# A change to a kernel

A Trainium2 kernel in raw Bass for eight cores. Each change is traced through the code before it is run; then its result is given, and at the end why.

## The inputs

From the reference program:

~~~python
kernel_name = 'mk_cond_seq_d2_seqx_r2_253ef5'
~~~

The reference program's inputs, by name, type and shape, before any split over the cores:

~~~text
x: float32 [4, 1024, 512]
itok_B_34_63: int32 [4]
fside_Bx16xSxS_0: float32 [4, 16, 1024, 1024]
condB_theta: float32 [4]
condB_phi: float32 [4]
mask_Bx1xSxS_bk0: bool [4, 1, 1024, 1024]
L0_cond_W_ada: float32 [512, 1024]
L0_cond_b_ada: float32 [1024]
L0_cond_Wq: float32 [512, 512]
L0_cond_bq: float32 [512]
L0_cond_Wk: float32 [512, 512]
L0_cond_bk: float32 [512]
L0_cond_Wv: float32 [512, 512]
L0_cond_bv: float32 [512]
L0_cond_Wo: float32 [512, 512]
L0_cond_bo: float32 [512]
L0_cond_W1: float32 [512, 2048]
L0_cond_b1: float32 [2048]
L0_cond_W2: float32 [2048, 512]
L0_cond_b2: float32 [512]
L0_cond_g2: float32 [512]
L0_cond_beta2: float32 [512]
~~~

## The kernel

This version passes the check below. Parts that the changes do not touch are left out, as marked.

~~~python
import math
import numpy as np
import concourse.bass as bass
from concourse import mybir
from concourse.alu_op_type import AluOpType as ALU
ACT = mybir.ActivationFunctionType
F32 = mybir.dt.float32
F32R = mybir.dt.float32r
BF16 = mybir.dt.bfloat16
U8 = mybir.dt.uint8
I32 = mybir.dt.int32
CORES = 8
P = 128
B, S, D, H, F = 4, 1024, 512, 16, 2048
SHARE = CORES // B
OWN = S // SHARE
CH = 512
NC = S // CH
DH = D // H
KT = D // P
FT = F // P
GH = P // DH
NG = H // GH
NT = OWN // P
NK = S // P
UNITS = NG * NT
STEPS = UNITS * GH
HALVES = 2 * UNITS
HALF = D // 2
TERMS = 3
RING = 13
PROJ = 1 + NC
PROJ_MM = TERMS * KT
EPS = 1e-5
MASKED = -1e30
RESCALE = 4000.0
TWO_PI = 2.0 * math.pi
SIN_MAX = 3.1415925
ROUND = 1.5 * 2.0 ** 23
GELU = 1.702
# ... lines 41 to 46 stand in the diff
PARAMS = (("freq", HALF // P), ("turns", 2), ("b_ada", 2 * KT), ("bq", NG), ("bk", NG), ("b1", FT), ("g2", KT), ("beta2", KT))
SPLIT = ((0, 0), (0, 1), (1, 0))
def wait_if(eng, sem, value):
    if value > 0:
        eng.wait_ge(sem, value)
class Memory:
    def __init__(self, nc):
        self.nc, self.at = nc, 0
        self.base = -(-nc.sbuf_base // 64) * 64
    def room(self, nbytes):
        start, self.at = self.at, self.at + -(-nbytes // 32) * 32
# ... lines 58 to 63 left out
def build_program(nc, io):
    mem = Memory(nc)
    new, put = mem.new, mem.put
    ident = new("ident", [P, P])
    identr = new("identr", [P, P], F32R)
    small = {n: new(n, s, d) for n, s, d in (
        ("tok_i", [P, 1], I32), ("tim", [P, 1], F32), ("quo", [P, 1], F32), ("rem", [P, 1], F32),
        ("quo_hi", [P, 1], F32R), ("ang", [P, 2, 4], F32), ("turn", [P, 2, 4], F32), ("trig", [P, 2, 4], F32),
        ("scale1", [P, KT], F32), ("shift", [P, KT], F32),
        ("params", [P, io["params"].shape[1]], F32), ("bqs", [P, NG], F32), ("b1s", [P, FT], F32), ("nsin", [P, 2], F32),
# ... lines 74 to 88 stand in the diff
        at += width
    freq, turns, bada, bq, bk, b1, g2, beta2 = (params[n] for n, _ in PARAMS)
    at_x = [mem.room(16 * KB) for _ in range(2)]
# ... lines 92 to 98 left out
    wqk = [put(at_wqk + p * 4 * KB, f"wqk{p}", [P, 2, KT, P], F32R) for p in range(2)]
    wqk_raw = put(at_wraw, "wqk_raw", [P, 2, KT, P])
# ... lines 101 to 103 left out
    maskneg = put(at_mask, "maskneg", [P, NT, S], BF16)
    ctx = [put(at_c + p * 8 * KB, f"ctx{p}", [P, NG, OWN], F32R) for p in range(2)]
# ... lines 106 to 109 left out
    mask8 = put(at_q + 4 * KB, "mask8", [P, NT, S], U8)
# ... lines 111 to 114 left out
    bo, b2 = (put(at_wraw + i * 2 * KB, n, [P, D]) for i, n in enumerate(("bo", "b2")))
    x2 = put(at_mask, "x2", [P, NT, D])
    hn = put(at_stage, "hn", [P, D])
    hfull = put(at_stage + 2 * KB, "hfull", [P, KT, P])
    hT = [put(at_probT + p * 8 * KB, f"hT{p}", [P, KT, OWN], F32R) for p in range(2)]
    w_raw = [put(at_x[1] + r * 4 * KB, f"w_raw{r}", [P, 2, D]) for r in range(WRING)]
    w_part = [[put(a + p * 4 * KB, f"w_part{r}_{p}", [P, 2, D], F32R) for p in range(2)]
# ... lines 122 to 126 left out
    ps_s = [nc.alloc_psum_tensor(f"ps_s{j}", [P, CH], F32) for j in range(GH)]
    ps_pT = [nc.alloc_psum_tensor(f"ps_pT{r}", [P, CH], F32) for r in range(2)]
    ps_x, ps_ctx = (nc.alloc_psum_tensor(n, [P, CH], F32) for n in ("ps_x", "ps_ctx"))
    ps_o = [ps_x, ps_x, ps_pT[0], ps_x]
    ps_u = [ps_pT[1], ps_ctx, ps_pT[0], ps_x]
    sem = nc.alloc_semaphore
    cond_loaded, bv_loaded, wv_loaded, mask_loaded = (sem(n) for n in ("cond_loaded", "bv_loaded", "wv_loaded", "mask_loaded"))
# ... lines 134 to 137 left out
    w_loaded = [sem(f"w_loaded{r}") for r in range(WRING)]
    out_stored = sem("out_stored")
    ident_step, cond_step, ang_ready, sin_done, cexp_done, silu_done = (sem(n) for n in (
        "ident_step", "cond_step", "ang_ready", "sin_done", "cexp_done", "silu_done"))
    eps_set, mom_done, std_done, nmr_done, ln_step, xn_own, xn_other = (sem(n) for n in (
        "eps_set", "mom_done", "std_done", "nmr_done", "ln_step", "xn_own", "xn_other"))
    ada_mm, ada_copied, ada_turned, ada_done, bqs_done = (sem(n) for n in ("ada_mm", "ada_copied", "ada_turned", "ada_done", "bqs_done"))
    xT_ready, xfull_done, x_hi, x_lo = (sem(n) for n in ("xT_ready", "xfull_done", "x_hi", "x_lo"))
    wv_hi, wv_lo, v_mm, v_done = (sem(n) for n in ("wv_hi", "wv_lo", "v_mm", "v_done"))
    wq_hi, wk_hi, wq_lo, wk_lo = (sem(n) for n in ("wq_hi", "wk_hi", "wq_lo", "wk_lo"))
    proj_mm, proj_hi, proj_lo = (sem(n) for n in ("proj_mm", "proj_hi", "proj_lo"))
    mask_done, mask_added, qk_done, half_done, max_done, exp_done = (sem(n) for n in (
# ... lines 150 to 161 stand in the diff
    SC = 1.0 / math.sqrt(DH)
    EARLY = [("proj", 0), ("proj", 1), ("v", 0), ("v", 1), ("v", 2), ("v", 3), ("proj", 2)]
    TURN_AT = 4
# ... lines 165 to 178 stand in the diff
        lo, hi = (i * KT * D // WO_PIECES // 2 * 2, (i + 1) * KT * D // WO_PIECES // 2 * 2)
        return x[:].rearrange("p k n -> p (k n)")[:, lo:hi]
    def part_of(n, p):
        a, i = divmod(n, PROJ)
        return qp[a % 2][p][:] if i == 0 else kp[a % 2][p][:, (i - 1) * CH:i * CH]
    def bias_of(n):
        a, i = divmod(n, PROJ)
        return bqs[:, a:a + 1] if i == 0 else bk[:, a:a + 1]
    def proj_bank(n):
        return early_bank[("proj", n)][:] if n < PROJ else ps_x[:]
    def turned_unit(g):
        w = g // 2 - 1
        return w if 0 <= w < UNITS else None
    def weighted_unit(g):
# ... lines 193 to 203 stand in the diff
        def _(sp):
            def load_x(i):
                c, r = divmod(i, NK // 4)
                sp.dma_start(xin[c][:, 2 * r:2 * r + 2, :], io["x"][:, 2 * i:2 * i + 2, :]).then_inc(x_loaded[i], 16)
            def load_wqk(a):
                if a:
                    sp.wait_ge(wq_lo, a)
                    sp.wait_ge(wk_lo, a)
                sp.dma_start(wqk_raw[:], io["wqk"][a]).then_inc(wqk_loaded, 16)
            def load_bias(s):
                un, j = divmod(s, GH)
                a, t = divmod(un, NT)
                if s >= RING:
                    sp.wait_ge(pT_ready, 2 * (s - RING + 1))
                sp.dma_start(row[s % RING][:], io["bias"][a * GH + j, t * P:(t + 1) * P, :]).then_inc(bias_loaded[s % RING], 16)
            def load_w(f):
                r = f % WRING
                if f >= WRING:
                    sp.wait_ge(w_lo, f - WRING + 1)
                elif r < 2:
                    sp.wait_ge(proj_mm, NG * PROJ)
# ... lines 225 to 230 stand in the diff
                sp.dma_start(ada[:, kt], io["W_ada"][kt * P:(kt + 1) * P, :]).then_inc(ada_loaded[kt], 16)
            load_wqk(0)
            load_x(2)
            load_x(3)
            sp.dma_start(wv_raw[:], io["Wv"]).then_inc(wv_loaded, 16)
            sp.dma_start(mask8[:], io["mask"]).then_inc(mask_loaded, 16)
            sp.dma_start(bv[:], io["bv"].partition_broadcast(P)).then_inc(bv_loaded, 16)
            for s in range(GH):
                load_bias(s)
            load_wqk(1)
            for s in range(GH, RING):
                load_bias(s)
            for g in range(HALVES):
                w = turned_unit(g)
                if w is not None:
                    for s in range(GH * w + 2 * (g % 2), GH * w + 2 * (g % 2) + 2):
                        if s + RING < STEPS:
# ... lines 248 to 254 stand in the diff
                    for dst, n in ((bo, "bo"), (b2, "b2")):
                        sp.dma_start(dst[:], io[n].partition_broadcast(P)).then_inc(rows_loaded, 16)
                    load_w(0)
                    load_w(1)
            for f in range(2, FT):
                load_w(f)
            for t in range(NT):
                sp.wait_ge(out_done, t + 1)
                sp.dma_start(io["out"][t * P:(t + 1) * P, :], out_sb[:, t, :]).then_inc(out_stored, 16)
            sp.wait_ge(out_stored, 16 * NT)
        @block.gpsimd
        def _(pool):
            pool.memset(ident[:], 0.0).then_inc(ident_step, 1)
            pool.wait_ge(ident_step, 1)
            pool.affine_select(out=ident[:], in_=ident[:], compare_op=ALU.not_equal, fill=1.0, base=0,
# ... lines 270 to 278 stand in the diff
            def low_context(w):
# ... lines 280 to 286 stand in the diff
                pool.tensor_tensor(w_part[r][1][:], w_raw[r][:], w_part[r][0][:].bitcast(F32), ALU.subtract).then_inc(w_lo, 1)
# ... lines 288 to 325 stand in the diff
                a, i = divmod(n, PROJ)
                c = max(i - 1, 0)
                if lo == 0:
                    pe.wait_ge(wk_lo if i else wq_lo, a + 1)
                todo = [(kt, x, y) for kt in range(KT) for x, y in SPLIT]
                for m in range(lo, hi):
                    kt, x, y = todo[m]
                    if n < PROJ and m % TERMS == 0:
# ... lines 334 to 346 left out
            def turn_x(c, lo, hi):
                for kt in range(lo, hi):
                    if c:
                        pe.wait_ge(xfull_done, kt + 1)
                    for r in range(NK // 2):
                        if kt == 0:
                            pe.wait_ge(xn_other if c else xn_own, r + 1)
                        tr = pe.transpose(ps_s[kt][:, r * P:(r + 1) * P], xin[c][:, r, kt * P:(kt + 1) * P], ident[:])
                    tr.then_inc(xT_ready, 1)
            def scores(g):
                un, half = divmod(g, 2)
# ... lines 358 to 365 left out
                for n, (x, y) in enumerate(SPLIT):
                    for j in range(GH):
                        rows = slice(j * DH, (j + 1) * DH)
                        mm = pe.matmul(ps_s[j][:], qp[a % 2][x][rows, qcols], kp[a % 2][y][rows, kcols], start=(n == 0), stop=(n == TERMS - 1))
                mm.then_inc(qk_done, 1)
            def turn(s):
                pe.wait_ge(exp_done, s + 1)
                for half in range(2):
                    wait_if(pe, pT_out[half], s)
                    for m in range(NK // 2):
                        kt = half * (NK // 2) + m
# ... lines 377 to 393 stand in the diff
                    for j in range(GH):
                        cols = slice((a * GH + j) * DH, (a * GH + j + 1) * DH)
                        mm = pe.matmul(ps_ctx[j * DH:(j + 1) * DH, 0:P], vst[:, kt, cols], probT[w % 2][:, j, kt, :],
                                       start=(kt == 0), stop=(kt == NK - 1))
                if NK - 1 in tiles:
                    mm.then_inc(pv_done, 1)
            def output(t):
                if t == 0:
                    pe.wait_ge(proj_lo, PROJ * NG)
                elif t == 2:
                    for half in range(2):
                        pe.wait_ge(pT_out[half], STEPS)
                else:
                    pe.wait_ge(x2_done, t - (t > 2))
                for kt in range(KT):
                    for part in range(2):
                        pe.matmul(ps_o[t][:, kt * P:(kt + 1) * P], xT[0][part][:, kt, t * P:(t + 1) * P], identr[:],
                                  start=(kt == 0 and part == 0), stop=False, skip_group_check=True)
                pe.wait_ge(wo_lo, WO_PIECES)
                pe.wait_ge(c_lo, FIRST_O + t + 1)
                for kt in range(KT):
                    for x, y in SPLIT:
                        mm = pe.matmul(ps_o[t][:], ctx[x][:, kt, t * P:(t + 1) * P], wo[y][:, kt, :], start=False,
                                       stop=(kt == KT - 1 and x == 1), skip_group_check=True)
                mm.then_inc(o_mm, 1)
            def turn_h(t):
                pe.wait_ge(hn_done, t + 1)
                pe.wait_ge(max_done, STEPS)
                for kt in range(KT):
                    tr = pe.transpose(ps_s[t][:, kt * P:(kt + 1) * P], hn[:, kt * P:(kt + 1) * P], ident[:])
                tr.then_inc(hT_ready, 1)
# ... lines 425 to 439 left out
            for m in range(2):
                tr = pe.transpose(ps_ctx[:, m * P:(m + 1) * P], ada_row[:, m * P:(m + 1) * P], ident[:])
# ... lines 442 to 454 left out
            pe.wait_ge(v_done, 2)
            values_of(3)
            pe.wait_ge(v_done, 3)
            project(2, 0, PROJ_MM)
            for g in range(HALVES + 2):
                w1, w2 = turned_unit(g), weighted_unit(g)
                half = g % 2
                if g < HALVES:
                    scores(g)
                for i in V_AT.get(g, ()):
                    if i == 5:
                        pe.wait_ge(proj_lo, PROJ)
                    else:
                        pe.wait_ge(v_done, {4: 4, 6: 5, 7: 6}[i])
# ... lines 469 to 476 stand in the diff
                        if n == PROJ:
# ... lines 478 to 491 stand in the diff
                    pe.wait_ge(w_lo, f + 1)
                    wait_if(pe, u_done, f - len(ps_u) + 1)
                if lo == 0 and f < len(ps_u):
                    pe.wait_ge(*((pT_out[1], STEPS), (cn_done, UNITS), (x2_done, NT - 1), (x2_done, NT))[f])
                pe.wait_ge(h_lo, hi)
                for kt in range(KT):
                    for x, y in SPLIT:
                        mm = pe.matmul(ps_u[f % len(ps_u)][:, cols], w_part[r][x][:, 0, kt * P:(kt + 1) * P], hT[y][:, kt, cols],
                                       start=(kt == 0 and x + y == 0), stop=(kt == KT - 1 and x == 1))
                if hi == NT:
                    mm.then_inc(u_mm, 1)
            def second(f, t):
                if t == 0:
                    pe.wait_ge(u_lo, f + 1)
                for x, y in SPLIT:
                    mm = pe.matmul(ps_s[t][:], u[f % NU][x][:, t * P:(t + 1) * P], w_part[f % WRING][y][:, 1, :],
                                   start=(f == 0 and x + y == 0), stop=(f == FT - 1 and x == 1))
# ... lines 509 to 523 stand in the diff
                elif f < FT:
                    hidden(f, 0, NT)
                if LAG <= f < FT + LAG - 2:
                    for t in range(NT):
                        second(f - LAG, t)
            for t in range(NT):
                for f in range(FT - 2, FT):
                    second(f, t)
        def copy_out(eng, do, s, half):
            un, j = divmod(s, GH)
# ... lines 534 to 538 left out
        def _(dve):
# ... lines 540 to 581 left out
            def normalise_x(i):
# ... lines 583 to 591 left out
                for k in range(2):
                    m = 2 * i + k
                    dve.tensor_scalar(xin[c][:, 2 * r + k, :], xin[c][:, 2 * r + k, :], mom[:, m, 0:1], rstd[:, m:m + 1],
                                      ALU.subtract, ALU.mult).then_inc(xn_own, 1)
            def parts_own(kt):
# ... lines 597 to 599 left out
                dve.tensor_tensor(xT[0][1][:, kt, :], xfull[kt % 2][:], xT[0][0][:, kt, :].bitcast(F32), ALU.subtract).then_inc(x_lo, 1)
            def low_other(kt):
                dve.wait_ge(x_hi, KT + kt + 1)
                dve.tensor_tensor(xT[1][1][:, kt, :], ps_s[kt][:], xT[1][0][:, kt, :].bitcast(F32), ALU.subtract).then_inc(x_lo, 1)
            def low_wq(a):
                dve.wait_ge(wq_hi, a + 1)
# ... lines 606 to 611 stand in the diff
                                         op0=ALU.add, op1=ALU.subtract).then_inc(proj_lo, 1)
            def add_bv(i):
                dve.wait_ge(v_mm, i + 1)
                if i == 0:
                    dve.wait_ge(bv_loaded, 16)
                dve.tensor_tensor(vst[:, i, :], early_bank[("v", i)][:], bv[:], ALU.add).then_inc(v_done, 1)
            stats_x(0)
            dve.wait_ge(cexp_done, 1)
            dve.tensor_scalar(turn_[:], turn_[:], 1.0, None, ALU.add).then_inc(silu_done, 1)
# ... lines 621 to 631 left out
            dve.tensor_scalar(bqs[:], bq, SC, None, ALU.mult).then_inc(bqs_done, 1)
# ... lines 633 to 635 left out
            ada_out = ps_ctx[:, 0:2 * P].rearrange("p (m j r) -> p j m r", m=2, r=ADA_W)[:, :, :, 0]
            def pairs(x):
                return x.rearrange("p (j m) -> p j m", m=2)
            dve.scalar_tensor_tensor(out=pairs(scale1[:]), in0=ada_out[:, 0:2], scalar=1.0, in1=pairs(bada[:, 0:KT]),
                                     op0=ALU.add, op1=ALU.add)
            dve.tensor_tensor(pairs(shift[:]), ada_out[:, 2:4], pairs(bada[:, KT:2 * KT]), ALU.add).then_inc(ada_done, 1)
# ... lines 642 to 649 stand in the diff
            normalise_x(2)
            normalise_x(3)
            low_proj(1)
# ... lines 653 to 655 left out
            for kt in range(1, KT):
                low_other(kt)
            add_bv(2)
# ... lines 659 to 664 stand in the diff
                keys = slice(half * CH, (half + 1) * CH)
                dve.wait_ge(qk_done, g + 1)
                if half == 0:
                    dve.wait_ge(mask_added, s + 1)
                    dve.tensor_tensor_reduce(row[s % RING][:, keys], ps_s[j][:], row[s % RING][:, keys], -1.0, 3.0e38, ALU.add,
                                             ALU.min, half_max[:, j:j + 1]).then_inc(half_done, 1)
                else:
                    dve.wait_ge(half_done, s + 1)
                    dve.tensor_tensor_reduce(row[s % RING][:, keys], ps_s[j][:], row[s % RING][:, keys], -1.0, half_max[:, j:j + 1], ALU.add,
                                             ALU.min, negmax[:, s:s + 1]).then_inc(max_done, 1)
# ... lines 675 to 688 stand in the diff
            lns2 = [0]
            def ln2_link(ins):
                lns2[0] += 1
                ins.then_inc(ln2_step, 1)
                dve.wait_ge(ln2_step, lns2[0])
            def residual(t):
# ... lines 695 to 701 stand in the diff
            def normalise_h(t):
                dve.wait_ge(std2_done, t + 1)
                ln2_link(dve.reciprocal(rstd2[:, t:t + 1], rstd2[:, t:t + 1]))
                wait_if(dve, hT_ready, t)
                dve.tensor_scalar(hn[:], x2[:, t, :], mom2[:, t, 0:1], rstd2[:, t:t + 1], ALU.subtract, ALU.mult).then_inc(hn_done, 1)
            def low_h(t):
                dve.wait_ge(h_hi, t + 1)
                cols = slice(t * P, (t + 1) * P)
                dve.tensor_tensor(hT[1][:, :, cols], hfull[:], hT[0][:, :, cols].bitcast(F32), ALU.subtract).then_inc(h_lo, 1)
# ... lines 711 to 716 stand in the diff
                if g == 1:
# ... lines 718 to 725 stand in the diff
                    out_of(GH * w1 + 2 * half, 1)
                    if half == 1:
                        inverse(w1)
                softmax_in(g, 2)
# ... lines 730 to 761 stand in the diff
                return dve.scalar_tensor_tensor(out=ov[:, :, m, e], in0=yv[:, :, m, 1 - e], scalar=sn,
                                                in1=ov[:, :, m, e], op0=ALU.mult, op1=ALU.add)
            def rotate_residual(t):
                dve.wait_ge(cos_done, t + 1)
                dve.wait_ge(nsin_done, 1)
                yv, ov = (x[:, t, :].rearrange("p (g m e) -> p g m e", m=2, e=2) for x in (x2, out_sb))
# ... lines 768 to 771 left out
            for f in range(FT):
                if f in ROTATE_AT:
                    rotate_residual(ROTATE_AT.index(f))
                dve.wait_ge(sig_done, f + 1)
                wait_if(dve, u_lo, f - 1)
                dve.scalar_tensor_tensor(out=uf[f % 2][:], in0=ps_u[f % len(ps_u)][:], scalar=b1[:, f:f + 1], in1=sig[f % 2][:],
# ... lines 778 to 783 stand in the diff
                yv = ps_s[t][:].rearrange("p (g m e) -> p g m e", m=2, e=2)
                ov = out_sb[:, t, :].rearrange("p (g m e) -> p g m e", m=2, e=2)
                for m in range(2):
                    dve.scalar_tensor_tensor(out=ov[:, :, m, :], in0=yv[:, :, m, :], scalar=trig[:, 1, 2 + m:3 + m],
                                             in1=ov[:, :, m, :], op0=ALU.mult, op1=ALU.add).then_inc(y_done, 1)
# ... lines 789 to 791 left out
                        last = add_sine(t, yv, ov, m, e)
                last.then_inc(out_done, 1)
            for t in range(NT):
# ... lines 795 to 802 stand in the diff
            def high_wq(a):
                act.wait_ge(wqk_loaded, 16 * (a + 1))
                wait_if(act, proj_mm, PROJ * (a - 1) + 1 if a else 0)
                act.activation(wqk[0][:, 0], wqk_raw[:, 0], ACT.Copy, scale=SC).then_inc(wq_hi, 1)
            def high_wk(a):
                act.wait_ge(wqk_loaded, 16 * (a + 1))
                wait_if(act, proj_mm, PROJ * a)
                act.copy(wqk[0][:, 1], wqk_raw[:, 1]).then_inc(wk_hi, 1)
            def high_proj(n):
# ... lines 812 to 822 stand in the diff
                               scale=rstd[:, m:m + 1], bias=nmr[:, m:m + 1]).then_inc(xn_other, 1)
            def full_own(kt):
                act.wait_ge(xT_ready, kt + 1)
                wait_if(act, x_lo, kt - 1)
                act.activation(xfull[kt % 2][:], ps_s[kt][:], ACT.Identity, scale=scale1[:, kt:kt + 1], bias=shift[:, kt:kt + 1]
# ... lines 828 to 846 left out
            high_proj(0)
            act.wait_ge(wv_loaded, 16)
            for kt in range(KT):
                act.copy(wv[0][:, kt], wv_raw[:, kt]).then_inc(wv_hi, 1)
            root_x(2)
            root_x(3)
# ... lines 853 to 861 stand in the diff
                un, j = divmod(s, GH)
                act.wait_ge(max_done, s + 1)
                if j == 0:
                    wait_if(act, rinv_done, un - 1)
                act.activation(row[s % RING][:], row[s % RING][:], ACT.Exp, scale=-1.0, bias=negmax[:, s:s + 1],
                               accum_out=rowsum[:, un % 2, j:j + 1]).then_inc(exp_done, 1)
            def out_of(s):
# ... lines 869 to 888 stand in the diff
                act.wait_ge(proj_mm, NG * PROJ)
                act.copy(wo_piece(wo[0], i), wo_piece(wo_raw, i)).then_inc(wo_hi, 1)
            def split_w(f):
                r = f % WRING
                act.wait_ge(w_loaded[r], 16 * (f // WRING + 1))
                if f >= WRING:
                    act.wait_ge(y_mm, NT * (f - WRING + 1))
                elif r < 2:
                    act.wait_ge(qk_done, HALVES)
                else:
                    act.wait_ge(pv_done, UNITS)
                act.copy(w_part[r][0][:], w_raw[r][:]).then_inc(w_hi, 1)
            def root_h(t):
                act.wait_ge(mom2_done, t + 1)
                act.activation(rstd2[:, t:t + 1], mom2[:, t, 1:2], ACT.Sqrt, bias=eps[:, 0:1]).then_inc(std2_done, 1)
            def affine_h(t):
                act.wait_ge(hT_ready, t + 1)
                wait_if(act, h_lo, t)
                for kt in range(KT):
                    aff = act.activation(hfull[:, kt, :], ps_s[t][:, kt * P:(kt + 1) * P], ACT.Identity,
# ... lines 909 to 943 stand in the diff
                    high_wk(WK_AT[g])
                if 0 <= g - WO_AT < WO_PIECES:
# ... lines 946 to 977 stand in the diff
                act.wait_ge(pv_done, UNITS)
                for m in range(2):
                    mul = act.activation(out_sb[:, t, :].rearrange("p (g m e) -> p g m e", m=2, e=2)[:, :, m, :],
                                         x2[:, t, :].rearrange("p (g m e) -> p g m e", m=2, e=2)[:, :, m, :], ACT.Copy,
                                         scale=trig[:, 1, 2 + m:3 + m])
                mul.then_inc(cos_done, 1)
            for f in range(FT):
# ... lines 985 to 994 left out
def kernel(**inputs):
# ... lines 996 to 1011 left out
    def core(c):
        b, h = divmod(c, SHARE)
        rows = slice(h * OWN, (h + 1) * OWN)
        def params(b):
# ... lines 1016 to 1024 left out
    io = {n: nc.dram_tensor(f"in_{n}", a.shape, mybir.dt.from_np(a.dtype), kind="ExternalInput").ap() for n, a in arrays[0].items()}
    io["out"] = nc.dram_tensor("out", [OWN, D], F32, kind="ExternalOutput").ap()
# ... lines 1027 to 1033 left out
~~~

## The check

Each version is built for the chip and then run in the instruction-level simulator with its race detector on. The run must end, and the outputs must be finite and agree with the reference within bounds. A version can fail by a data race, a semaphore race, a deadlock, NaN or inf, wrong values, a read of memory that it has not written, or a refusal by the build. The simulator fills memory that was never written with NaN and refuses most reads of bytes that still belong to an earlier tile. The race detector takes semaphore waits and drains, with what follows from them, as order. Queue order serves between TensorE's matmuls and transposes, except in the row-tile case below; on another engine it does not order a compute instruction's write after an earlier compute instruction's read, whatever the distance. It also counts as data races, when nothing orders them, two engines on one PSUM bank and 32-partition quadrant, reads included; two matmuls from different row tiles of one tiling mode into one bank and quadrant; and two Pool instructions in which different Q7 cores both read or both write the same 16 partitions, the cores being counted from each operand's start partition. A wait on an engine's compute instruction covers its earlier compute instructions. Most reads of SBUF or PSUM bytes last written under another tensor's name are refused, padding included.

## Change 1, to the kernel above

~~~diff
--- before.py
+++ after.py
@@ -41,6 +41,7 @@
 LAG = 2
 NU = 4
 WRING = 4
+NCN = 4
 ADA_W = DH
 WARM_X, WARM_PROJ = 43, 10
 KB = 1024
@@ -74,15 +75,15 @@
         ("stats", [P, NK, 6], F32), ("mom", [P, NK, 2], F32), ("rstd", [P, NK], F32), ("nmr", [P, NK], F32),
         ("stats2", [P, NT, 6], F32), ("mom2", [P, NT, 2], F32), ("rstd2", [P, NT], F32),
         ("negmax", [P, STEPS], F32), ("half_max", [P, GH], F32), ("rowsum", [P, 2, GH], F32), ("rinv", [P, 2, GH], F32),
-        ("eps", [P, 1], F32), ("rb", [P, P], F32), ("rbT", [P, P], F32), ("cn", [P, 2, P], F32),
+        ("eps", [P, 1], F32), ("poison", [P, NT], F32), ("cn", [P, NCN, P], F32),
         ("silu", [P, KT, ADA_W], F32), ("ada_row", [P, 2 * P], F32))}
     tok_i, tim, quo, rem, quo_hi, ang, turn_, trig = (small[n] for n in (
         "tok_i", "tim", "quo", "rem", "quo_hi", "ang", "turn", "trig"))
     scale1, shift, bqs, b1s, nsin, stats, mom, rstd, nmr = (small[n] for n in (
         "scale1", "shift", "bqs", "b1s", "nsin", "stats", "mom", "rstd", "nmr"))
     stats2, mom2, rstd2, silu, ada_row = (small[n] for n in ("stats2", "mom2", "rstd2", "silu", "ada_row"))
-    eps, negmax, half_max, rowsum, rinv, rb, rbT, cn = (small[n] for n in (
-        "eps", "negmax", "half_max", "rowsum", "rinv", "rb", "rbT", "cn"))
+    eps, negmax, half_max, rowsum, rinv, poison, cn = (small[n] for n in (
+        "eps", "negmax", "half_max", "rowsum", "rinv", "poison", "cn"))
     params, at = {}, 0
     for n, width in PARAMS:
         params[n] = small["params"][:, at:at + width]
@@ -150,12 +151,11 @@
         "mask_done", "mask_added", "qk_done", "half_done", "max_done", "exp_done"))
     pT_ready = sem("pT_ready")
     pT_out = [sem(f"pT_out{h}") for h in range(2)]
-    sum_checked = sem("sum_checked")
-    rinv_done, rb_done, rb_turned, rbT_out, pv_done, cn_done, c_hi, c_lo = (sem(n) for n in (
-        "rinv_done", "rb_done", "rb_turned", "rbT_out", "pv_done", "cn_done", "c_hi", "c_lo"))
+    rinv_done, rb_turned, pv_done, cn_done, c_hi, c_lo, poison_done = (sem(n) for n in (
+        "rinv_done", "rb_turned", "pv_done", "cn_done", "c_hi", "c_lo", "poison_done"))
     wo_hi, wo_lo, o_mm, x2_done, ln2_step, mom2_done, std2_done, hn_done = (sem(n) for n in (
         "wo_hi", "wo_lo", "o_mm", "x2_done", "ln2_step", "mom2_done", "std2_done", "hn_done"))
-    hT_ready, h_aff, h_hi, h_lo = (sem(n) for n in ("hT_ready", "h_aff", "h_hi", "h_lo"))
+    hT_ready, h_aff, h_late, h_hi, h_lo = (sem(n) for n in ("hT_ready", "h_aff", "h_late", "h_hi", "h_lo"))
     w_hi, w_lo, u_mm, sig_done, u_done, u_hi, u_lo = (sem(n) for n in ("w_hi", "w_lo", "u_mm", "sig_done", "u_done", "u_hi", "u_lo"))
     b1s_done, nsin_done, x2b_done, y_mm, y_done, cos_done, rot_done, out_done = (sem(n) for n in (
         "b1s_done", "nsin_done", "x2b_done", "y_mm", "y_done", "cos_done", "rot_done", "out_done"))
@@ -165,14 +165,15 @@
     V_AT = {0: (4, 5), 1: (6, 7)}
     early_bank = {("proj", 0): ps_x, ("proj", 1): ps_ctx, ("v", 0): ps_x, ("v", 1): ps_ctx, ("v", 2): ps_x,
                   ("v", 3): ps_ctx, ("proj", 2): ps_x, ("v", 4): ps_ctx, ("v", 5): ps_x, ("v", 6): ps_ctx, ("v", 7): ps_x}
-    PROJ_AT = {2: (3, 0, 12), 3: (4, 0, 12), 4: (5, 0, 6), 5: (5, 6, 12)}
+    PROJ_AT = {2: (3, 0, 12), 3: (4, 0, 6), 4: (4, 6, 12), 5: (5, 0, 6), 6: (5, 6, 12)}
     for a, first in ((2, 7), (3, 15)):
         for i, (start, n) in enumerate(((first, 2), (first + 2, 3), (first + 5, 3))):
             for k in range(n):
                 PROJ_AT[start + k] = (PROJ * a + i, k * PROJ_MM // n, (k + 1) * PROJ_MM // n)
     WQ_AT, WK_AT = {4: 2, 12: 3}, {6: 2, 15: 3}
-    WO_AT, WO_PIECES = 24, 6
+    WO_AT, WO_PIECES = 26, 6
     FIRST_O = UNITS - NT
+    OUTPUT_AT = {2 * FIRST_O + 6: 0, 2 * FIRST_O + 8: 1}
     def on_act(s, half):
         return half == 0 or s % GH == 1
     def wo_piece(x, i):
@@ -193,11 +194,12 @@
         w = g // 2 - 2
         return w if 0 <= w < UNITS else None
     def finished_unit(g):
-        w = g // 2 - 3
-        return w if g % 2 == 0 and 0 <= w < UNITS else None
+        w = (g - 5) // 2
+        return w if g % 2 == 1 and 0 <= w < UNITS else None
+    C_LAG = 6
     AHEAD = WRING - LAG + 1
     ROTATE_AT = range(4, 4 + 2 * NT, 2)
-    EARLY_U, EARLY_T = 2, 2
+    EARLY_T = 2
     block = nc.Block()
     with block:
         @block.sync
@@ -225,6 +227,8 @@
                 else:
                     sp.wait_ge(wo_lo, WO_PIECES)
                 sp.dma_start(w_raw[r][:], io["W12"][f]).then_inc(w_loaded[r], 16)
+            sp.dma_start(tok_i[:], io["tok"]).then_inc(cond_loaded, 16)
+            sp.dma_start(small["params"][:], io["params"]).then_inc(cond_loaded, 16)
             load_x(0)
             load_x(1)
             for kt in range(KT):
@@ -248,7 +252,7 @@
                             load_bias(s + RING)
                 if g in (2, 8):
                     load_wqk(2 if g == 2 else 3)
-                if g == WO_AT - 1:
+                if g == 23:
                     sp.wait_ge(proj_mm, NG * PROJ)
                     sp.dma_start(wo_raw[:], io["Wo"]).then_inc(wo_loaded, 16)
                     sp.wait_ge(wk_lo, NG)
@@ -270,9 +274,6 @@
                                pattern=[[-1, P]], channel_multiplier=1).then_inc(ident_step, 1)
             pool.wait_ge(ident_step, 2)
             pool.tensor_copy(identr[:], ident[:]).then_inc(ident_step, 1)
-            def turn_mask(t):
-                pool.wait_ge(mask_loaded, 16)
-                pool.tensor_scalar(maskneg[:, t, :], mask8[:, t, :], MASKED, None, ALU.mult).then_inc(mask_done, 1)
             def low_wk(a):
                 pool.wait_ge(wk_hi, a + 1)
                 pool.tensor_tensor(wqk[1][:, 1], wqk_raw[:, 1], wqk[0][:, 1].bitcast(F32), ALU.subtract).then_inc(wk_lo, 1)
@@ -280,7 +281,7 @@
                 pool.wait_ge(c_hi, w + 1)
                 a, t = divmod(w, NT)
                 cols = slice(t * P, (t + 1) * P)
-                pool.tensor_tensor(ctx[1][:, a, cols], cn[:, w % 2, :], ctx[0][:, a, cols].bitcast(F32), ALU.subtract).then_inc(c_lo, 1)
+                pool.tensor_tensor(ctx[1][:, a, cols], cn[:, w % NCN, :], ctx[0][:, a, cols].bitcast(F32), ALU.subtract).then_inc(c_lo, 1)
             def low_w(f):
                 r = f % WRING
                 pool.wait_ge(w_hi, f + 1)
@@ -288,38 +289,30 @@
             for kt in range(KT):
                 pool.wait_ge(wv_hi, kt + 1)
                 pool.tensor_tensor(wv[1][:, kt], wv_raw[:, kt], wv[0][:, kt].bitcast(F32), ALU.subtract).then_inc(wv_lo, 1)
-            turn_mask(0)
             for s in range(STEPS):
                 un, j = divmod(s, GH)
-                if j == 0 and 0 < un < NT:
-                    turn_mask(un)
                 if j == 0 and un < NT:
                     pool.wait_ge(mask_done, un + 1)
                 pool.wait_ge(bias_loaded[s % RING], 16 * (s // RING + 1))
                 pool.tensor_tensor(row[s % RING][:], row[s % RING][:], maskneg[:, un % NT, :], ALU.add).then_inc(mask_added, 1)
                 if s == GH - 1:
-                    low_wk(1)
                     pool.tensor_scalar(b1s[:], b1, GELU, None, ALU.mult).then_inc(b1s_done, 1)
                     pool.tensor_scalar(nsin[:], trig[:, 0, 2:4], -1.0, None, ALU.mult).then_inc(nsin_done, 1)
                 for g, a in WK_AT.items():
-                    if s == 2 * g + 4:
+                    if s == 2 * g + 12:
                         low_wk(a)
-                if j == 1 and un >= 4:
-                    low_context(un - 4)
-            for w in (UNITS - 4, UNITS - 3):
+                if j == 1 and un >= C_LAG:
+                    low_context(un - C_LAG)
+            for w in range(UNITS - C_LAG, UNITS - 1):
                 low_context(w)
             low_w(0)
-            low_w(1)
-            low_context(UNITS - 2)
             low_context(UNITS - 1)
-            low_w(2)
-            low_w(3)
+            for f in range(1, WRING):
+                low_w(f)
             for t in range(NT):
                 pool.wait_ge(hn_done, t + 1)
                 pool.wait_ge(rows_loaded, 16 * 2)
                 pool.tensor_tensor(x2[:, t, :], x2[:, t, :], b2[:], ALU.add).then_inc(x2b_done, 1)
-            for f in range(WRING, FT):
-                low_w(f)
         @block.tensor
         def _(pe):
             def project(n, lo, hi):
@@ -377,17 +370,19 @@
                         tr = pe.transpose(ps_pT[half][:, m * P:(m + 1) * P], row[s % RING][:, kt * P:(kt + 1) * P], ident[:])
                     tr.then_inc(pT_ready, 1)
             def turn_rb(w):
-                pe.wait_ge(rb_done, w + 1)
+                pe.wait_ge(rinv_done, w + 1)
                 if w == 0:
                     pe.wait_ge(v_done, NK)
                 wait_if(pe, cn_done, w)
-                pe.transpose(ps_ctx[:, P:2 * P], rb[:], ident[:]).then_inc(rb_turned, 1)
+                for j in range(GH):
+                    tr = pe.transpose(ps_ctx[j * DH:(j + 1) * DH, P:2 * P], rinv[:, w % 2, j:j + 1].to_broadcast([P, DH]), ident[:])
+                tr.then_inc(rb_turned, 1)
             def context(w, tiles):
                 a = w // NT
                 if 0 in tiles:
                     pe.wait_ge(pT_out[0], GH * (w + 1))
-                    pe.wait_ge(rbT_out, w + 1)
                     pe.wait_ge(v_done, NK)
+                    wait_if(pe, cn_done, w)
                 if NK // 2 in tiles:
                     pe.wait_ge(pT_out[1], GH * (w + 1))
                 for kt in tiles:
@@ -469,8 +464,12 @@
                     values_of(i)
                 if w1 is not None:
                     turn(GH * w1 + 2 * half)
-                if half == 0 and w2 is not None:
-                    turn_rb(w2)
+                if w2 is not None:
+                    if half == 0:
+                        turn_rb(w2)
+                    context(w2, range(half * NK // 2, (half + 1) * NK // 2))
+                if w1 is not None:
+                    turn(GH * w1 + 2 * half + 1)
                 if g in PROJ_AT:
                     n, lo, hi = PROJ_AT[g]
                     if lo == 0:
@@ -478,14 +477,8 @@
                             pe.wait_ge(v_done, NK)
                         pe.wait_ge(proj_lo, n)
                     project(n, lo, hi)
-                if g == 2 * FIRST_O + 7:
-                    output(0)
-                if g == HALVES + 1:
-                    output(1)
-                if w1 is not None:
-                    turn(GH * w1 + 2 * half + 1)
-                if w2 is not None:
-                    context(w2, range(half * NK // 2, (half + 1) * NK // 2))
+                if g in OUTPUT_AT:
+                    output(OUTPUT_AT[g])
             def hidden(f, lo, hi):
                 r, cols = f % WRING, slice(lo * P, hi * P)
                 if lo == 0:
@@ -509,15 +502,16 @@
                 mm.then_inc(y_mm, 1)
             turn_h(0)
             turn_rb(UNITS - 1)
+            output(2)
             context(UNITS - 1, range(NK))
-            output(2)
             turn_h(1)
+            hidden(0, 0, EARLY_T)
             output(3)
+            hidden(1, 0, EARLY_T)
             turn_h(2)
-            for f in range(len(ps_u)):
-                if f == EARLY_U:
-                    turn_h(NT - 1)
-                hidden(f, 0, EARLY_T)
+            hidden(2, 0, EARLY_T)
+            hidden(3, 0, EARLY_T)
+            turn_h(3)
             for f in range(FT + LAG):
                 if f < len(ps_u):
                     hidden(f, EARLY_T, NT)
@@ -606,6 +600,13 @@
                 dve.scalar_tensor_tensor(out=wqk[1][:, 0].rearrange("p k n -> p (k n)"), in0=wqk_raw[:, 0].rearrange("p k n -> p (k n)"), scalar=SC,
                                          in1=wqk[0][:, 0].rearrange("p k n -> p (k n)").bitcast(F32),
                                          op0=ALU.mult, op1=ALU.subtract).then_inc(wq_lo, 1)
+            def low_wk(a):
+                dve.wait_ge(wk_hi, a + 1)
+                dve.tensor_tensor(wqk[1][:, 1], wqk_raw[:, 1], wqk[0][:, 1].bitcast(F32), ALU.subtract).then_inc(wk_lo, 1)
+            def low_w(f):
+                r = f % WRING
+                dve.wait_ge(w_hi, f + 1)
+                dve.tensor_tensor(w_part[r][1][:], w_raw[r][:], w_part[r][0][:].bitcast(F32), ALU.subtract).then_inc(w_lo, 1)
             def low_proj(n):
                 dve.wait_ge(proj_hi, n + 1)
                 dve.scalar_tensor_tensor(out=part_of(n, 1), in0=proj_bank(n), scalar=bias_of(n), in1=part_of(n, 0).bitcast(F32),
@@ -642,8 +643,7 @@
             low_wq(0)
             for kt in range(KT):
                 parts_own(kt)
-            dve.wait_ge(wk_hi, 1)
-            dve.tensor_tensor(wqk[1][:, 1], wqk_raw[:, 1], wqk[0][:, 1].bitcast(F32), ALU.subtract).then_inc(wk_lo, 1)
+            low_wk(0)
             stats_x(2)
             low_proj(0)
             stats_x(3)
@@ -659,6 +659,7 @@
             add_bv(3)
             low_proj(2)
             low_wq(1)
+            low_wk(1)
             def softmax_in(g, j):
                 un, half = divmod(g, 2)
                 s = GH * un + j
@@ -675,14 +676,11 @@
             def inverse(w):
                 dve.wait_ge(exp_done, GH * (w + 1))
                 wait_if(dve, rb_turned, w)
-                dve.scalar_tensor_tensor(out=rowsum[:, w % 2, :], in0=negmax[:, GH * w:GH * (w + 1)], scalar=-0.1 * MASKED,
-                                         in1=rowsum[:, w % 2, :], op0=ALU.is_lt, op1=ALU.mult).then_inc(sum_checked, 1)
-                dve.wait_ge(sum_checked, w + 1)
                 dve.reciprocal(rinv[:, w % 2, :], rowsum[:, w % 2, :]).then_inc(rinv_done, 1)
             def finish_context(w):
                 dve.wait_ge(pv_done, w + 1)
-                wait_if(dve, c_lo, w - 1)
-                dve.tensor_tensor(cn[:, w % 2, :], ps_ctx[:, 0:P], rbT[:], ALU.mult).then_inc(cn_done, 1)
+                wait_if(dve, c_lo, w - NCN + 1)
+                dve.tensor_tensor(cn[:, w % NCN, :], ps_ctx[:, 0:P], ps_ctx[:, P:2 * P], ALU.mult).then_inc(cn_done, 1)
             def out_of(s, half):
                 if not on_act(s, half):
                     copy_out(dve, dve.tensor_copy, s, half)
@@ -695,7 +693,12 @@
                 dve.wait_ge(o_mm, t + 1)
                 dve.wait_ge(rows_loaded, 16 * 2)
                 dve.wait_ge(mask_added, STEPS)
-                dve.tensor_tensor(x2[:, t, :], ps_o[t][:], bo[:], ALU.add).then_inc(x2_done, 1)
+                if t == 0:
+                    first_head = negmax[:, 0:GH * NT].rearrange("p (t j) -> p t j", j=GH)[:, :, 0]
+                    dve.tensor_scalar(poison[:], first_head, -MASKED, 0.0, ALU.mult, ALU.mult).then_inc(poison_done, 1)
+                    dve.wait_ge(poison_done, 1)
+                dve.scalar_tensor_tensor(out=x2[:, t, :], in0=ps_o[t][:], scalar=poison[:, t:t + 1], in1=bo[:], op0=ALU.add, op1=ALU.add
+                                         ).then_inc(x2_done, 1)
                 dve.wait_ge(x2_done, t + 1)
                 ln2_link(dve.bn_stats(stats2[:, t, :], x2[:, t, :]))
                 dve.bn_aggr(mom2[:, t, :], stats2[:, t, :]).then_inc(mom2_done, 1)
@@ -711,6 +714,11 @@
             def low_wo(i):
                 dve.wait_ge(wo_hi, i + 1)
                 dve.tensor_tensor(wo_piece(wo[1], i), wo_piece(wo_raw, i), wo_piece(wo[0], i).bitcast(F32), ALU.subtract).then_inc(wo_lo, 1)
+            def affine_h(t):
+                dve.wait_ge(hT_ready, t + 1)
+                for kt in range(KT):
+                    dve.tensor_scalar(hfull[:, kt, :], ps_s[t][:, kt * P:(kt + 1) * P], g2[:, kt:kt + 1], beta2[:, kt:kt + 1],
+                                      ALU.mult, ALU.add).then_inc(h_late, 1)
             for g in range(HALVES):
                 w1, w3 = turned_unit(g), finished_unit(g)
                 half = g % 2
@@ -718,8 +726,6 @@
                     add_bv(5)
                 if g == 2:
                     add_bv(7)
-                if w3 is not None:
-                    finish_context(w3)
                 softmax_in(g, 0)
                 softmax_in(g, 1)
                 if w1 is not None:
@@ -730,32 +736,36 @@
                 softmax_in(g, 3)
                 if g < 2:
                     add_bv(4 + 2 * g)
+                if w1 is not None:
+                    out_of(GH * w1 + 2 * half + 1, 1)
+                if w3 is not None:
+                    finish_context(w3)
                 if g in PROJ_AT and PROJ_AT[g][2] == PROJ_MM:
                     low_proj(PROJ_AT[g][0])
-                if w1 is not None:
-                    out_of(GH * w1 + 2 * half + 1, 1)
                 if g in WQ_AT:
                     low_wq(WQ_AT[g])
                 if 0 <= g - WO_AT < WO_PIECES:
                     low_wo(g - WO_AT)
-            finish_context(UNITS - 3)
+            out_of(STEPS - 4, 1)
             residual(0)
-            out_of(STEPS - 4, 1)
+            out_of(STEPS - 3, 1)
+            inverse(UNITS - 1)
+            out_of(STEPS - 2, 1)
             normalise_h(0)
-            out_of(STEPS - 2, 1)
-            inverse(UNITS - 1)
             out_of(STEPS - 1, 1)
+            finish_context(UNITS - 2)
             residual(1)
-            finish_context(UNITS - 2)
+            normalise_h(1)
             low_h(0)
-            normalise_h(1)
+            residual(2)
             finish_context(UNITS - 1)
-            residual(2)
+            normalise_h(2)
             low_h(1)
-            normalise_h(2)
+            affine_h(2)
             residual(3)
             low_h(2)
             normalise_h(3)
+            affine_h(3)
             low_h(3)
             def add_sine(t, yv, ov, m, e):
                 sn = (trig[:, 0, 2 + m:3 + m], nsin[:, m:m + 1])[e]
@@ -778,6 +788,8 @@
                                          op0=ALU.add, op1=ALU.mult).then_inc(u_done, 1)
                 dve.wait_ge(u_hi, f + 1)
                 dve.tensor_tensor(u[f % NU][1][:], uf[f % 2][:], u[f % NU][0][:].bitcast(F32), ALU.subtract).then_inc(u_lo, 1)
+                if WRING <= f + AHEAD < FT:
+                    low_w(f + AHEAD)
             def finish(t):
                 dve.wait_ge(rot_done, t + 1)
                 dve.wait_ge(y_mm, NT * (FT - 2) + 2 * (t + 1))
@@ -795,8 +807,6 @@
                 finish(t)
         @block.scalar
         def _(act):
-            act.dma_start(tok_i[:], io["tok"]).then_inc(cond_loaded, 16)
-            act.dma_start(small["params"][:], io["params"]).then_inc(cond_loaded, 16)
             def root_x(i):
                 act.wait_ge(mom_done, i + 1)
                 act.activation(rstd[:, 2 * i:2 * i + 2], mom[:, 2 * i:2 * i + 2, 1], ACT.Sqrt, bias=eps[:, 0:1]).then_inc(std_done, 1)
@@ -812,11 +822,13 @@
                 act.wait_ge(proj_mm, n + 1)
                 if n == 0:
                     act.wait_ge(bqs_done, 1)
-                if n == PROJ:
-                    act.wait_ge(mask_done, NT)
                 if n == PROJ + 1:
                     act.wait_ge(wv_lo, KT)
                 act.activation(part_of(n, 0), proj_bank(n), ACT.Identity, bias=bias_of(n)).then_inc(proj_hi, 1)
+            def turn_mask(t):
+                if t == 0:
+                    act.wait_ge(mask_loaded, 16)
+                act.activation(maskneg[:, t, :], mask8[:, t, :], ACT.Copy, scale=MASKED).then_inc(mask_done, 1)
             def normal_x(m):
                 act.wait_ge(nmr_done, m - NK // 2 + 1)
                 act.activation(xin[1][:, m - NK // 2, :], xin[1][:, m - NK // 2, :], ACT.Identity,
@@ -853,9 +865,13 @@
             high_proj(1)
             for m in range(NK // 2, NK):
                 normal_x(m)
+            turn_mask(0)
             for kt in range(KT):
                 parts_other(kt)
+            turn_mask(1)
             high_proj(2)
+            for t in range(2, NT):
+                turn_mask(t)
             high_wq(1)
             high_wk(1)
             def exponential(s):
@@ -869,20 +885,12 @@
                 for half in range(2):
                     if on_act(s, half):
                         copy_out(act, act.copy, s, half)
-            def broadcast_rb(w):
-                act.wait_ge(rinv_done, w + 1)
-                wait_if(act, rb_turned, w)
-                act.copy(rb[:].rearrange("p (j d) -> p j d", j=GH), rinv[:, w % 2, :].unsqueeze(2).to_broadcast([P, GH, DH])).then_inc(rb_done, 1)
-            def rb_out(w):
-                act.wait_ge(rb_turned, w + 1)
-                wait_if(act, cn_done, w)
-                act.copy(rbT[:], ps_ctx[:, P:2 * P]).then_inc(rbT_out, 1)
             def high_context(w):
                 a, t = divmod(w, NT)
                 act.wait_ge(cn_done, w + 1)
                 if w == 0:
                     act.wait_ge(v_mm, NK)
-                act.copy(ctx[0][:, a, t * P:(t + 1) * P], cn[:, w % 2, :]).then_inc(c_hi, 1)
+                act.copy(ctx[0][:, a, t * P:(t + 1) * P], cn[:, w % NCN, :]).then_inc(c_hi, 1)
             def high_wo(i):
                 act.wait_ge(wo_loaded, 16)
                 act.wait_ge(qk_done, 2 * (UNITS - NT))
@@ -909,35 +917,30 @@
                                          scale=g2[:, kt:kt + 1], bias=beta2[:, kt:kt + 1])
                 aff.then_inc(h_aff, 1)
             def high_h(t):
-                act.wait_ge(h_aff, t + 1)
+                if t < 2:
+                    act.wait_ge(h_aff, t + 1)
                 if t == 0:
                     act.wait_ge(pv_done, UNITS - 1)
                 act.copy(hT[0][:, :, t * P:(t + 1) * P], hfull[:]).then_inc(h_hi, 1)
             for g in range(HALVES):
                 half = g % 2
-                projected = PROJ_AT[g][0] if g in PROJ_AT and PROJ_AT[g][2] == PROJ_MM else None
-                w0, w1, w2, w3 = g // 2, turned_unit(g), weighted_unit(g), finished_unit(g)
+                w0, w1 = g // 2, turned_unit(g)
                 if half == 0 and w1 is not None:
                     exponential(GH * w1 + 2)
                     out_of(GH * w1)
-                    if w2 is not None:
-                        rb_out(w2)
+                    if finished_unit(g - 1) is not None:
+                        high_context(finished_unit(g - 1))
                     exponential(GH * w1 + 3)
-                    if projected is not None:
-                        high_proj(projected)
                     out_of(GH * w1 + 1)
-                    if w3 is not None:
-                        high_context(w3)
                 if half == 1:
                     if w1 is not None:
                         out_of(GH * w1 + 2)
                     exponential(GH * w0)
                     exponential(GH * w0 + 1)
-                    if projected is not None:
-                        high_proj(projected)
                     if w1 is not None:
                         out_of(GH * w1 + 3)
-                        broadcast_rb(w1)
+                if g in PROJ_AT and PROJ_AT[g][2] == PROJ_MM:
+                    high_proj(PROJ_AT[g][0])
                 if g in WQ_AT:
                     high_wq(WQ_AT[g])
                 if g in WK_AT:
@@ -946,32 +949,30 @@
                     high_wo(g - WO_AT)
             exponential(STEPS - 2)
             out_of(STEPS - 4)
-            rb_out(UNITS - 2)
+            high_context(UNITS - 3)
             exponential(STEPS - 1)
             out_of(STEPS - 3)
-            high_context(UNITS - 3)
             out_of(STEPS - 2)
             root_h(0)
             split_w(0)
             out_of(STEPS - 1)
-            broadcast_rb(UNITS - 1)
             high_context(UNITS - 2)
-            rb_out(UNITS - 1)
-            root_h(1)
             affine_h(0)
             high_h(0)
+            root_h(1)
+            high_context(UNITS - 1)
             split_w(1)
-            high_context(UNITS - 1)
             affine_h(1)
             high_h(1)
             root_h(2)
             split_w(2)
-            affine_h(2)
+            act.wait_ge(h_late, KT)
             high_h(2)
             root_h(3)
             split_w(3)
-            affine_h(3)
+            act.wait_ge(h_late, 2 * KT)
             high_h(3)
+            act.activation(quo[:], eps[:], ACT.Sigmoid)
             act.wait_ge(b1s_done, 1)
             def cosines(t):
                 act.wait_ge(x2b_done, t + 1)
~~~

### Trace

1. The diff, in order:
 - `NCN = 4`; `cn` grows to 4 slots; `rb` and `rbT` go; `poison` [P,4] comes.
 - Semaphores `sum_checked`, `rb_done`, `rbT_out` go; `poison_done`, `h_late` come.
 - `PROJ_AT` is respread over g=3..6; `WO_AT` goes from 24 to 26; `OUTPUT_AT` places output(0) and output(1).
 - `finished_unit` is now on odd g; `C_LAG = 6`; `EARLY_U` goes.
 - SP takes the tok and params loads; the Wo load stays at g=23.
 - Pool loses `turn_mask`, `low_wk(1)` and the late `low_w`; `low_wk` moves to s=2g+12.
 - PE: `turn_rb` makes four transposes of broadcast `rinv` into ps_ctx; context waits `cn_done`; loop and tail are reordered.
 - DVE: new `low_wk`, `low_w`, `affine_h`; `inverse` is shorter; `finish_context` reads ps_ctx twice; residual adds `poison`.
 - ACT: takes `turn_mask`, drops `broadcast_rb` and `rb_out`, reorders the tail and adds a Sigmoid into `quo`.

2. Constants. SHARE=2, OWN=512, NT=4, DH=32, GH=4, NG=4, UNITS=16, STEPS=64, HALVES=32, FIRST_O=12. PE's main loop runs g=0..33, with scores for g=0..31. The DVE and ACT loops run g=0..31.

3. `cn` ring. `wait_if(dve, c_lo, w - NCN + 1)`: for w=4 this asks c_lo>=1, so low_context(0) has read slot 0; for w=15 it asks 12, so context 11 is done. ACT's read precedes c_hi, and Pool waits on c_hi. Can Pool be late? low_context(w-4) runs at un=w+2, j=1, and needs bias row 4w+9, freed by turn(4w-4) at g=2w. finish_context(w) runs at g=2w+5. The ring holds.

4. `rinv`. Four transposes take a [P,32] broadcast and write [32,P] at partitions 32j of ps_ctx, columns 128..255. `pe.wait_ge(rinv_done, w + 1)` orders the read. inverse(w) waits rb_turned>=w, so the slot's reader turn_rb(w-2) is done. These are column tiles, which may share a bank. A later `start` clears bits of the bank, not data, so the transposed values survive context(w).

5. `finish_context` multiplies `ps_ctx[:, 0:P]` by `ps_ctx[:, P:2 * P]`: two tensor inputs from PSUM. The Trainium skill's page "PSUM — Partial Sum Buffer" says that a VectorE instruction may take only one, the second being read as zeros without an error. On the chip every normalised context would be zero. Whether the builder refuses this or the simulator models it is not stated. This is an open fault that would show as F or H.

6. Masks. Pool waits mask_done>=un+1; ACT produces four. `mask8` lies at at_q + 4 KB, and high_proj(3) has lost `act.wait_ge(mask_done, NT)`. Does ACT then overwrite `mask8` after its own read with no order? wq_hi=2 is incremented after turn_mask(3), low_wq(1) waits for it, wq_lo=2 gates project(3) on PE, and ACT waits proj_mm>=4. That chain closes the write-after-read. The bytes of q and k themselves are in left-out lines.

7. Weights. Pool's low_wk(2) falls at s=24, whose bias row needs turn(11) at g=7; SP waits wk_lo>=3 at g=8, after loading rows 25 and 26. PE first needs wk_lo=3 at g=9 for n=7. low_wk(3) falls at s=42, whose row needs turn(29) at g=16; PE needs it at g=17 for n=10. No cycle.

8. `poison`. For a row with an allowed key, negmax is of ordinary size, so times 1e30 times 0 gives zero. inverse(14) waited exp_done>=60, which follows the negmax writes it reads. The result is finite and ordered by poison_done.

9. Wo pieces against output(0). On DVE, `if 0 <= g - WO_AT < WO_PIECES: low_wo(g - WO_AT)` with WO_AT=26 and six pieces gives g=26 -> piece 0, g=28 -> piece 2, g=31 -> piece 5. ACT's high_wo has the same schedule, so its piece 5 is also at g=31. On PE, `OUTPUT_AT = {2 * FIRST_O + 6: 0, ...}` puts output(0) at g=30. Inside it stands `pe.wait_ge(wo_lo, WO_PIECES)`, that is wo_lo>=6. Before the change the pieces ended at g=29 and output(0) ran at g=31.

10. Can piece 5 be made before PE passes g=30? low_wo(5) stands at the end of DVE's g=31. Before it DVE runs softmax_in(31, 0), which has `dve.wait_ge(qk_done, g + 1)`, so qk_done>=32. qk_done rises once per scores(g). scores(31) is issued at the top of PE's g=31, after output(0) of g=30. PE therefore waits for wo_lo=6 with qk_done at most 31, and DVE waits for qk_done=32 with wo_lo at 5. No other printed line increments wo_lo. ACT is also held: exponential(60) at g=31 needs max_done=61, which comes from the same softmax_in(31, 0), and it stands before high_wo(5). The cycle closes on every schedule.

11. Is anything else of output(0) held? c_lo>=13 needs finish_context(12) at DVE g=29, high_context(12) at ACT g=30 after out_of(56), and low_context(12) on Pool after its loop. Row 63 needs turn(50) at g=27. That wait can be met, so the wo_lo wait is the one that never ends.

12. Tail, briefly. output(1) at g=32 needs x2_done=1 and c_lo=14. turn_rb(15) needs cn_done=15 from finish_context(14), which DVE reaches after out_of(63). h_late is raised 4 times per call; ACT asks 4 and then 8. These would be consistent, but are not reached.

13. Ranking. The cycle between PE's output(0) and DVE's g=31 is certain and stops the run before any output is stored. The double PSUM operand would come first only if the build refuses it, and the documented behaviour is silent zeros; as wrong values it would be seen only in a run that ends. The forecast is a deadlock.

Verdict before the run: it deadlocks (chance of passing: 2 in 100).

### Result

The version was refused by the build.

~~~text
AssertionError: tensor_tensor: in0 and in1 cannot both be in PSUM; an instruction reads at most one non-scalar input from PSUM (copy one to SBUF first)
  line 1028, in kernel: build_program(nc, io)
  line 532, in build_program: @block.vector
  line 742, in _: finish_context(w3)
  line 683, in finish_context: dve.tensor_tensor(cn[:, w % NCN, :], ps_ctx[:, 0:P], ps_ctx[:, P:2 * P], ALU.mult).then_inc(cn_done, 1)
~~~

## Trying a fix

Step 5 found the refused operands: line 683, `finish_context`, names `ps_ctx[:, 0:P]` and `ps_ctx[:, P:2 * P]` as in0 and in1. The `cn` slot can hold a waited copy. Steps 9 and 10 found the hidden cycle; `WO_AT = 25` puts piece 5 at g=30.

~~~diff
--- before.py
+++ after.py
@@ -152,6 +152,6 @@
     pT_ready = sem("pT_ready")
     pT_out = [sem(f"pT_out{h}") for h in range(2)]
-    rinv_done, rb_turned, pv_done, cn_done, c_hi, c_lo, poison_done = (sem(n) for n in (
-        "rinv_done", "rb_turned", "pv_done", "cn_done", "c_hi", "c_lo", "poison_done"))
+    rinv_done, rb_turned, rbT_out, pv_done, cn_done, c_hi, c_lo, poison_done = (sem(n) for n in (
+        "rinv_done", "rb_turned", "rbT_out", "pv_done", "cn_done", "c_hi", "c_lo", "poison_done"))
     wo_hi, wo_lo, o_mm, x2_done, ln2_step, mom2_done, std2_done, hn_done = (sem(n) for n in (
         "wo_hi", "wo_lo", "o_mm", "x2_done", "ln2_step", "mom2_done", "std2_done", "hn_done"))
@@ -172,5 +172,5 @@
                 PROJ_AT[start + k] = (PROJ * a + i, k * PROJ_MM // n, (k + 1) * PROJ_MM // n)
     WQ_AT, WK_AT = {4: 2, 12: 3}, {6: 2, 15: 3}
-    WO_AT, WO_PIECES = 26, 6
+    WO_AT, WO_PIECES = 25, 6
     FIRST_O = UNITS - NT
     OUTPUT_AT = {2 * FIRST_O + 6: 0, 2 * FIRST_O + 8: 1}
@@ -681,5 +681,7 @@
                 dve.wait_ge(pv_done, w + 1)
                 wait_if(dve, c_lo, w - NCN + 1)
-                dve.tensor_tensor(cn[:, w % NCN, :], ps_ctx[:, 0:P], ps_ctx[:, P:2 * P], ALU.mult).then_inc(cn_done, 1)
+                dve.tensor_copy(cn[:, w % NCN, :], ps_ctx[:, P:2 * P]).then_inc(rbT_out, 1)
+                dve.wait_ge(rbT_out, w + 1)
+                dve.tensor_tensor(cn[:, w % NCN, :], ps_ctx[:, 0:P], cn[:, w % NCN, :], ALU.mult).then_inc(cn_done, 1)
             def out_of(s, half):
                 if not on_act(s, half):
~~~

The multiply now has one PSUM input, its copy is waited for, and `c_lo` frees the slot before the copy. No space is added and one semaphore comes back. Piece 5 now needs only `scores(30)` and `turn(57)`, both issued before `output(0)`. The remaining risk is a race or a refusal in the reordered tail, in the broadcast transposes or in the left-out overlays, none of which has yet been run. Chance of passing: 62 in 100.

The patched version was refused by the build.

~~~text
DOES NOT COMPILE: (Matmult: I-984)Source Kernel "kernel:"File "kernel.py",line 378 [INTERNAL_ERROR] [NCC_IBIR151] PSUM partition on transpose matrix multiplication outputs must be 0, got partition 32 instead!
[cut]
~~~

### A second try, on top of the first

The first try's fault is gone: the build now goes past `finish_context` and shows a fault it hid. NCC_IBIR151, at line 378 of kernel.py, says that a transpose's PSUM output must start at partition 0, got 32; the rest is cut. In `turn_rb` the change writes `ps_ctx[j * DH:(j + 1) * DH, P:2 * P]` with `pe.transpose`. With `DH` = 32, j=0 starts at 0, j=1 at the refused 32, and j=2 and j=3 at 64 and 96. A repair must keep four broadcasts in one bank without transpose mode. An ordinary matmul with the broadcast `rinv` column as stationary and `ident` as moving operand gives the same values, and `context` already writes such partition slices by matmul. Every other printed transpose takes all partitions of its output tile.

~~~diff
--- before.py
+++ after.py
@@ -376,6 +376,7 @@
                 wait_if(pe, cn_done, w)
                 for j in range(GH):
-                    tr = pe.transpose(ps_ctx[j * DH:(j + 1) * DH, P:2 * P], rinv[:, w % 2, j:j + 1].to_broadcast([P, DH]), ident[:])
-                tr.then_inc(rb_turned, 1)
+                    mm = pe.matmul(ps_ctx[j * DH:(j + 1) * DH, P:2 * P], rinv[:, w % 2, j:j + 1].to_broadcast([P, DH]), ident[:],
+                                   start=True, stop=True)
+                mm.then_inc(rb_turned, 1)
             def context(w, tiles):
                 a = w // NT
~~~

Each product sums one `rinv` value times 1.0 with zeros, so the broadcast keeps its value, and row sums are finite and not zero. Shapes, bank, waits and the count of `rb_turned` stay. `context` starts its group later in the same bank, which clears bits and not data. The risks are a refusal of the step-0 stationary operand and a race or a hang in the reordered tail, which no run has yet reached. Chance of passing: 66 in 100.

The patched version passed the check.

The pass confirms that the copied operand and the matmul broadcasts are accepted and agree with the reference; it was not run on a chip. The patch cures both refusals, at the price of one more DVE copy. No run tested `WO_AT = 25` alone. "Piece 5 now needs only" is false: ACT's `high_context(12)` precedes it and needs `context(12)`. "A repair must" is too strong: one transpose of a full `rb` tile, as before the change, also starts at partition 0.

## Why change 1 failed

The deciding rule is one non-scalar PSUM input for each VectorE instruction. The builder asserts it, and the Trainium skill's page "PSUM — Partial Sum Buffer" gives the same limit. Before the change ACT copied the turned reciprocals with `act.copy(rbT[:], ps_ctx[:, P:2 * P])`, so the multiply took its second input from SBUF. No semaphore or schedule plays a part.

The runs showed a second fault behind it, known from the backend's message: the transposes of this kernel's `turn_rb` may write PSUM only from partition 0. The old `pe.transpose(ps_ctx[:, P:2 * P], rb[:], ident[:])` met that, because it turned one full tile. The change split it into four outputs, each on its own 32 partitions. An ordinary float32 matmul may write at those partitions, as `context` does.

On a chip. The build refuses this version, so no program exists and nothing reaches a chip.

The trace in hindsight. Step 5 had the right pair and the right rule, then left it as "an open fault that would show as F or H". Step 13 ranked it below the deadlock on the assumption that the build might let the line through. A check made while `build_program` traces the instruction comes before any wait between engines, and the line was a fault by the page's rule whether or not the build caught it.

Step 4 recounted the four transposes and their partitions, and asked only about the bank, the order and the cleared bits. It did not ask whether a transpose may start at those partitions, and the second run refused that.

The cycle of steps 9 and 10 recounts correctly, but no run reached it, as the build stopped first. The patched version does not have it: `WO_AT, WO_PIECES = 25, 6` ends the pieces at g=30, and their waits can be met before PE reaches `output(0)` in that step.

To carry over. When a change removes an SBUF copy of a PSUM result, check the space of every tensor input of the VectorE instruction that used it. When it splits a transpose, check the start partition of each output. Rank either fault as met at the build, before any deadlock.
